# A change to a kernel

A Trainium2 kernel in raw Bass. Each change is traced through the code before it is run; then its result is given, and at the end why.

## The inputs

From the reference program:

~~~python
kernel_name = 'mk_perceiver_d2_seqx_r4_52f1ef'
~~~

The reference program's inputs, by name, type and shape:

~~~text
x: float32 [8, 64, 256]
ctx_1024: float32 [8, 1024, 256]
mask_BxSxS2_bk0: bool [8, 64, 1024]
L0_xattn_Wq: float32 [256, 256]
L0_xattn_Wkv: float32 [512, 256]
L0_xattn_Wo: float32 [256, 256]
L0_xattn_nbias: float32 [1]
L0_attn_W_B: float32 [256, 256]
L0_attn_b_B: float32 [256]
L0_attn_W_C: float32 [256, 256]
L0_attn_b_C: float32 [256]
L0_attn_W_dt1: float32 [256, 64]
L0_attn_b_dt1: float32 [64]
L0_attn_W_dt2: float32 [64, 256]
L0_attn_b_dt2: float32 [256]
L0_attn_omega_base: float32 [256]
L0_attn_D: float32 [256]
L0_attn_W_out: float32 [256, 256]
L0_attn_b_out: float32 [256]
L0_ffn_q_w: float32 [256, 256]
L0_ffn_q_b: float32 [256]
L0_ffn_k_w: float32 [256, 128]
L0_ffn_k_b: float32 [128]
L0_ffn_v_w: float32 [256, 128]
L0_ffn_v_b: float32 [128]
L0_ffn_o_w: float32 [256, 256]
L0_ffn_o_b: float32 [256]
L0_ffn_router_w: float32 [256, 8]
L0_ffn_router_b: float32 [8]
L0_ffn_w1: float32 [8, 256, 512]
L0_ffn_b1: float32 [8, 512]
L0_ffn_w2: float32 [8, 512, 256]
L0_ffn_b2: float32 [8, 256]
L1_xattn_w_q: float32 [256, 1024]
L1_xattn_w_k: float32 [256, 1024]
L1_xattn_w_v: float32 [256, 1024]
L1_xattn_w_o: float32 [1024, 256]
L1_attn_Wq: float32 [256, 512]
L1_attn_bq: float32 [512]
L1_attn_Wk: float32 [256, 512]
L1_attn_bk: float32 [512]
L1_attn_Wv: float32 [256, 512]
L1_attn_bv: float32 [512]
L1_attn_Wo: float32 [512, 256]
L1_attn_bo: float32 [256]
L1_attn_alpha: float32 [8, 64]
L1_attn_aug_param: float32 [1, 8, 64]
L1_attn_ln_scale: float32 [256]
L1_attn_ln_bias: float32 [256]
L1_ffn_Wg: float32 [256, 8]
L1_ffn_bg: float32 [8]
L1_ffn_W1: float32 [8, 256, 1024]
L1_ffn_b1: float32 [8, 1024]
L1_ffn_W2: float32 [8, 1024, 256]
L1_ffn_b2: float32 [8, 256]
~~~

## The kernel

This version passes the check below. Parts that the changes do not touch are left out, as marked.

~~~python
import concourse.bass as bass
from concourse import mybir
from contextlib import ExitStack
F32 = mybir.dt.float32
F32R = mybir.dt.float32r
BF16 = mybir.dt.bfloat16
U8 = mybir.dt.uint8
ALU = mybir.AluOpType
ACT = mybir.ActivationFunctionType
AX = mybir.AxisListType.X
P = 128
B, T, D = 8, 64, 256
NT = B * T
TT = NT // P
DC = D // P
S = 1024
KT = S // P
# ... lines 18 to 20 left out
def bc(ap, axis, n):
    v = ap.unsqueeze(axis)
    shape = list(v.shape)
    shape[axis] = n
    return v.broadcast_to(shape)
# ... lines 26 to 35 left out
    def step(ins, wait=True):
        count[0] += 1
        ins.then_inc(sem, 1)
        if wait:
            engine.wait_ge(sem, count[0])
    return step
class Core:
# ... lines 43 to 46 left out
        self.xnT = self.sb("xnT", [P, DC, NT])
# ... lines 48 to 54 left out
        self.psum = ctx.enter_context(nc.psum_tensor("ps", [P, 4096], F32))
        self.ps = [self.psum[:, 1024 * i:1024 * i + 1024] for i in range(4)]
    def sb(self, name, shape, dt=F32, ctx=None):
        return (ctx or self.ctx).enter_context(self.nc.sbuf_tensor(name, shape, dt))
    def sem(self, name):
        s = self.nc.alloc_semaphore(name=name)
        self.sems.append(s)
        return s
# ... lines 63 to 68 left out
    def warm(self, bank, count):
        for _ in range(count):
            self.nc.tensor.matmul(self.bank(bank)[:, 0:P], self.ident[:], self.ident[:], start=True, stop=True)
    def bank(self, i):
        return self.ps[i // 2][:, 512 * (i % 2):512 * (i % 2) + 512]
class Norm:
# ... lines 75 to 80 left out
        self.xnT = core.sem(tag + "_xnT_ready")
# ... lines 82 to 115 left out
    def scalar_transposed(self, eng):
        c, nc = self.c, self.c.nc
        eng.wait_ge(self.xnT_psum, TT)
        nc.scalar.copy(c.xnT[:, 0, :], c.bank(0)).then_inc(self.xnT, 1)
    def tensor(self, eng, warm=12):
# ... lines 121 to 128 left out
        eng.wait_ge(self.xnT, DC)
def product3(nc, out, a, b, start, stop, skip=False):
    for n, (i, j) in enumerate(((0, 0), (0, 1), (1, 0))):
        last = nc.tensor.matmul(out, a[i], b[j], start=start and n == 0, stop=stop and n == 2,
                                skip_group_check=skip)
    return last
def xattn0(core, x_d, ctxT_d, maskT_d, wqT_d, wkvT_d, woT_d, nbias_d):
    nc = core.nc
    H, HD = 16, 16
    HC = P // HD
    RT, HR = 4, 2
    NU, NP = 4, 4
    PIECES = 8
    LAST = B * KT
    BIG = 1e30
    with ExitStack() as ctx:
        sb = lambda name, shape, dt=F32: core.sb("a_" + name, shape, dt, ctx)
        sem = lambda name: core.sem("a_" + name)
# ... lines 147 to 160 stand in the diff
        halfmask, pairmask = sb("halfmask", [P, HC // 2]), sb("pairmask", [P, HR])
        mask_u8 = sb("mask_u8", [P, KT, T], U8)
        floor = sb("floor", [P, 1])
        big = sb("big", [P, KT, T])
# ... lines 165 to 173 stand in the diff
        hi_ready, lo_ready = sem("hi_ready"), sem("lo_ready")
        w_hi, w_lo = sem("w_hi"), sem("w_lo")
        cap_ready, floor_ready, mask_read = sem("cap_ready"), sem("floor_ready"), sem("mask_read")
# ... lines 177 to 204 stand in the diff
        def _(pool):
            g = nc.gpsimd
# ... lines 207 to 213 stand in the diff
            step(g.affine_select(out=headmask[:], in_=headmask[:], compare_op=ALU.is_ge, fill=0.0,
# ... lines 215 to 235 stand in the diff
                if n < 4:
                    c, h = n % 2, n // 2
                    if b >= 2:
                        act.wait_ge(s_psum, KT * (b - 1))
                    A.copy(kT[b % 2][:, c, 512 * h:512 * h + 512], bank).then_inc(kv_ready, 1)
# ... lines 241 to 248 stand in the diff
                    act.wait_ge(pv, n - NP + 1)
                A.activation(pr[:, n % NP, :], u[:, n % NU, :], ACT.Square, bias=nb[:],
# ... lines 251 to 257 stand in the diff
                evict(0, n)
# ... lines 259 to 275 stand in the diff
                            squares(n)
# ... lines 277 to 294 stand in the diff
                dve.wait_ge(mask_read, b + 1)
                V.tensor_scalar(cap[b % 2][:], bc(big[:], 2, DC * HR), floor[:], None, ALU.add).then_inc(cap_ready, 1)
            def clamp(n):
                b, k = n // KT, n % KT
                dve.wait_ge(s_psum, 2 * (n // 2) + 2)
# ... lines 300 to 303 left out
                side = slice(256 * (n % 2), 256 * (n % 2) + 256)
                V.scalar_tensor_tensor(u[:, n % NU, :].rearrange("p (r w) -> p r w", r=RT),
                                       core.psum[:, 0:2048].rearrange("p (r w) -> p r w", r=RT)[:, :, side], floor[:],
# ... lines 307 to 339 stand in the diff
                for j in range(KT // 2):
                    for i in range(2):
                        n = KT * b + 2 * j + 2 + i
                        if n < LAST:
                            clamp(n)
                    if j == 0 and b > 0:
# ... lines 346 to 357 stand in the diff
            w2 = (wkv_hi, wkv_lo)
            def piece(b, n):
                m = PIECES * b + n
                c2 = (ctx_hi[b % 2], ctx_lo[b % 2])
                bank = core.bank(4 + n % 2)
                if n == 0:
                    pe.wait_ge(lo_ready, DC * (b + 1))
                if m >= 2:
                    pe.wait_ge(kv_ready, m - 1)
# ... lines 367 to 377 left out
                last.then_inc(kv_psum, 1)
            def scores(n):
                b, k = n // KT, n % KT
                if k == 0:
                    pe.wait_ge(kv_ready, PIECES * b + 4)
                    pe.wait_ge(qd_ready, DC * (b + 1))
                if n >= 2:
                    pe.wait_ge(u_ready, 2 * (n // 2))
                for c in range(DC):
                    first = 256 * (n % 2) + P * c
                    for r in range(RT):
                        rows = slice(32 * r, 32 * r + 32)
                        last = t.matmul(core.bank(r)[:, first:first + P],
                                        kT[b % 2][rows, c, k * P:(k + 1) * P],
                                        qd[b % 2][rows, c, :, :].rearrange("p h t -> p (h t)"), start=True, stop=True)
                last.then_inc(s_psum, 1)
# ... lines 394 to 416 stand in the diff
                piece(0, n)
# ... lines 418 to 424 stand in the diff
                                    start=k == 0, stop=k == DC - 1)
# ... lines 426 to 428 left out
            for b in range(B):
                for j in range(KT // 2):
                    n = KT * b + 2 * j
                    for i in range(2):
                        if n + 2 + i < LAST:
# ... lines 434 to 450 stand in the diff
    fit = np.polynomial.chebyshev.Chebyshev.fit(e, np.log1p(e) / e, 10, domain=[0, 1])
# ... lines 452 to 457 left out
def memory0(core, a):
# ... lines 459 to 463 left out
    HALVES = 2
    with ExitStack() as ctx:
        sb = lambda name, shape, dt=F32: core.sb("b_" + name, shape, dt, ctx)
# ... lines 467 to 473 stand in the diff
        lead, factors = log1p_factors()
# ... lines 475 to 479 left out
        phi, turns, sn, cs, half = wide("phi"), wide("turns"), wide("sn"), wide("cs"), wide("half")
        content, cr, ci, mr, mi = wide("content"), wide("cr"), wide("ci"), wide("mr"), wide("mi")
# ... lines 482 to 487 stand in the diff
        ez_abs, ez_ready, square_ready = sem("ez_abs"), sem("ez_ready"), sem("square_ready")
# ... lines 489 to 493 left out
        y_psum, base_ready, x_out = sem("y_psum"), sem("base_ready"), sem("x_out")
        norm = Norm(core, "b")
        x, xn, xnT = core.x, core.xn, core.xnT
        part = lambda v, h: v[:, 2 * h:2 * h + 2, :]
        sums = lambda i, h: core.bank(i + h).rearrange("p (j d) -> p j d", d=D)
# ... lines 499 to 513 stand in the diff
            step = stepper(pool, pool_step)
            g.memset(t1[RANK:RANK + 1, :], 1.0).then_inc(rows_ready, 1)
            pool.wait_ge(rows_ready, 1)
            g.memset(ones[:], 1.0).then_inc(rows_ready, 1)
            pool.wait_ge(rows_ready, 2)
            for i, (shift_i, _) in enumerate(factors):
                g.memset(shift[:, i:i + 1], shift_i * gain).then_inc(const, 1)
            g.memset(one[:], 1.0).then_inc(const, 1)
            step(g.memset(tri[:], 1.0))
            step(g.affine_select(out=tri[:], in_=tri[:], compare_op=ALU.is_ge, fill=0.0, base=0,
                                 pattern=[[1, P]], channel_multiplier=-1))
            g.memset(tri[0:T, T:P], 0.0).then_inc(rows_ready, 1)
# ... lines 526 to 528 left out
            step(g.tensor_tensor(base[:], xn[:], bc(skip[:], 1, TT), ALU.mult))
            g.tensor_tensor(base[:], base[:], x[:], ALU.add).then_inc(base_ready, 1)
        @block.scalar
        def _(act):
            A = nc.scalar
            norm.scalar(act)
            A.activation(dummy[:], core.ident[:, 0:1], ACT.Exp)
            act.wait_ge(dt_in, 64)
            act.wait_ge(t1_psum, 1)
            A.activation(t1[0:RANK, :], core.bank(2)[0:RANK, :], ACT.Identity, bias=bdt1[:]).then_inc(t1_ready, 1)
            act.wait_ge(const, len(factors) + 1)
# ... lines 540 to 545 stand in the diff
                for i in range(len(factors)):
                    A.activation(part(square[i], h), part(ez, h), ACT.Square, bias=shift[:, i:i + 1],
                                 scale=gain).then_inc(square_ready, 1)
            for h in range(HALVES):
                act.wait_ge(r_ready, h + 1)
                A.activation(part(sn, h), part(phi, h), ACT.Sin).then_inc(sn_ready, 1)
                A.activation(part(half, h), part(phi, h), ACT.Sin, scale=0.5).then_inc(half_ready, 1)
                act.wait_ge(half_ready, h + 1)
                A.activation(part(half, h), part(half, h), ACT.Square).then_inc(half_squared, 1)
                act.wait_ge(half_squared, h + 1)
                A.activation(part(cs, h), part(half, h), ACT.Identity, bias=one[:], scale=-2.0).then_inc(cs_ready, 1)
            for h in range(HALVES):
                act.wait_ge(retT_psum, h + 1)
                A.copy(retT[:, :, 2 * P * h:2 * P * h + 2 * P],
                       core.bank(2 + h).rearrange("p (c n) -> p c n", c=DC)).then_inc(retT_ready, 1)
        @block.vector
        def _(dve):
# ... lines 563 to 565 left out
            def softplus(h):
# ... lines 567 to 571 left out
                V.tensor_tensor(part(poly, h), part(poly, h), bc(omega[:], 1, 2), ALU.mult).then_inc(w_ready, 1)
# ... lines 573 to 584 left out
            def real(h):
                dve.wait_ge(cs_ready, h + 1)
                V.tensor_tensor(part(cr, h), part(content, h), part(cs, h), ALU.mult).then_inc(cr_ready, 1)
            def retrieve(h):
# ... lines 589 to 593 left out
                dve.wait_ge(c_psum, h + 1)
                V.tensor_tensor(part(mr, h), sums(6, h), part(mr, h), ALU.mult).then_inc(ret_ready, 1)
            norm.vector(dve, step)
            dve.wait_ge(e_in, 32)
            for h in range(HALVES):
                dve.wait_ge(ez_abs, h + 1)
                step(V.tensor_scalar(part(relu, h), sums(0, h), 0.0, None, ALU.max), False)
            softplus(0)
            softplus(1)
            for h in range(HALVES):
                dve.wait_ge(b_psum, h + 1)
                step(V.tensor_tensor(part(content, h), sums(4, h), part(xn, h), ALU.mult), h == 1)
# ... lines 606 to 614 left out
            for h in range(HALVES):
                dve.wait_ge(y_psum, h + 1)
                V.tensor_tensor(part(x, h), part(base, h), sums(0, h), ALU.add).then_inc(x_out, 1)
        @block.tensor
        def _(pe):
# ... lines 620 to 629 stand in the diff
                return last
            norm.tensor(pe)
            pe.wait_ge(dt_in, 64)
            for c in range(DC):
# ... lines 634 to 667 stand in the diff
                    for j in range(2):
                        last = t.transpose(core.bank(2 + h)[:, P * (2 * c + j):P * (2 * c + j) + P],
                                           mr[:, 2 * h + j, c * P:(c + 1) * P], core.ident[:])
                last.then_inc(retT_psum, 1)
# ... lines 672 to 686 stand in the diff
        sb = lambda name, shape: core.sb(tag + name, shape, F32, ctx)
# ... lines 688 to 694 left out
        sem = lambda name: core.sem(tag + "_gate_" + name)
        self.inn, self.const = sem("in"), sem("const")
        self.logits, self.shifted, self.exp = sem("logits"), sem("shifted"), sem("exp")
        self.weights, self.wT_psum, self.wT_ready = sem("weights"), sem("wT_psum"), sem("wT_ready")
    def sync(self, sp, w, b):
        sp.dma_start(self.rw[:], w.rearrange("(c p) e -> p c e", p=P)).then_inc(self.inn, 16)
        sp.dma_start(self.rb[:], b.partition_broadcast(P)).then_inc(self.inn, 16)
    def gpsimd(self, step):
        g = self.c.nc.gpsimd
        step(g.memset(self.tri[:], 1.0))
        g.affine_select(out=self.tri[:], in_=self.tri[:], compare_op=ALU.is_gt, fill=0.0, base=0,
                        pattern=[[1, E], [-1, E]], channel_multiplier=0).then_inc(self.const, 1)
    def vector(self, dve, step):
        V = self.c.nc.vector
        p, w = self.p, self.w
        dve.wait_ge(self.const, 1)
# ... lines 711 to 715 left out
        V.tensor_tensor(p[:], p[:], bc(self.mx[:], 2, E), ALU.subtract).then_inc(self.shifted, 1)
# ... lines 717 to 728 left out
        last = V.scalar_tensor_tensor(w[:], self.rank[:], float(self.top), p[:], ALU.is_lt, ALU.mult)
# ... lines 730 to 738 left out
    def scalar(self, act):
        A = self.c.nc.scalar
# ... lines 741 to 750 left out
class Experts:
    LAG, RH, RG = 2, 4, 4
    def __init__(self, core, ctx, tag, gate, hidden, func, in_ready, in_count):
# ... lines 754 to 756 left out
        sb = lambda name, shape, dt=F32: core.sb(tag + name, shape, dt, ctx)
        NF, HF = self.NF, self.NF // 2
# ... lines 759 to 767 left out
        sem = lambda name: core.sem(tag + "_" + name)
        self.b_in = sem("b_in")
# ... lines 770 to 779 left out
    def load(self, sp, e, i, w1_d, w2_d):
        rows = self.HF * P
        one = slice(e, e + 1) if isinstance(e, int) else bass.ds(e, 1)
        if i < 2:
            src = w1_d[one, :, i * rows:(i + 1) * rows].rearrange("o (c p) f -> (o p) c f", p=P)
            dst = self.w1[i]
        else:
            src = w2_d[one, (i - 2) * rows:(i - 1) * rows, :].rearrange("o (f p) d -> (o p) f d", p=P)
# ... lines 788 to 819 left out
    def high(self, act, e, i):
        raw, (hi, _) = self.parts()[i]
        NF, HF = self.NF, self.HF
# ... lines 823 to 829 left out
    def scalar(self, act, inT):
        A, NF = self.c.nc.scalar, self.NF
        def body(e):
            for f in range(NF):
# ... lines 834 to 836 left out
                bias = self.b1[:, e, f:f + 1] if isinstance(e, int) else self.b1[:, bass.ds(e, 1), f]
                A.activation(self.h[:, f % self.RH, :], self.c.bank(f % 4), self.func,
                             bias=bias).then_inc(self.h_ready, 1)
# ... lines 840 to 854 left out
        V, x = self.c.nc.vector, self.c.x
# ... lines 856 to 970 left out
def ffn0(core, a):
    nc = core.nc
    H, HD = 16, 8
    HP = H // 2
    with ExitStack() as ctx:
        sem = lambda name: core.sem("c_" + name)
# ... lines 977 to 981 left out
        x, xn, xnT = core.x, core.xn, core.xnT
# ... lines 983 to 985 left out
            wo, bo = sb("wo", [P, D]), sb("bo", [P, DC])
            bq, bk, bv = sb("bq", [P, 1]), sb("bk", [P, 1]), sb("bv", [P, P])
            headmask = sb("headmask", [P, H])
            qT, kT = sb("qT", [P, NT]), sb("kT", [P, NT])
# ... lines 990 to 992 left out
            pr = sb("pr", [P, 2, H, T])
            pT = sb("pT", [P, 2, HP * P])
            ao, aoT = sb("ao", [P, TT, H, HD]), sb("aoT", [P, NT])
            w_in, const, pool_step, dve_step = sem("w_in"), sem("const"), sem("pool_step"), sem("dve_step")
            qk_psum, v_psum, qk_ready, kd_dve, kd_pool, vd_ready = (sem("qk_psum"), sem("v_psum"), sem("qk_ready"),
                                                                    sem("kd_dve"), sem("kd_pool"), sem("vd_ready"))
            s_psum, s_shifted, p_ready, pT_psum, pT_ready = (sem("s_psum"), sem("s_shifted"), sem("p_ready"),
                                                             sem("pT_psum"), sem("pT_ready"))
# ... lines 1001 to 1153 left out
def xattn1(core, a):
    nc = core.nc
    H, HD = 16, 64
    HP = H // 2
    NG = HP // 2
    x, xn, xnT = core.x, core.xn, core.xnT
    with ExitStack() as ctx:
# ... lines 1161 to 1177 left out
            w_in, wk_hi, wk_lo = sem("w_in"), sem("wk_hi"), sem("wk_lo")
            q_psum, q_hi, q_lo = sem("q_psum"), sem("q_hi"), sem("q_lo")
            c_psum, c_act, c_dve, dve_step = sem("c_psum"), sem("c_act"), sem("c_dve"), sem("dve_step")
# ... lines 1181 to 1242 left out
        wv, wo = core.sb("g_wv", [P, DC, H * HD], F32, ctx), core.sb("g_wo", [P, HP, D], F32, ctx)
        v_in = core.sem("g_w_in")
        with ExitStack() as inner:
            sb = lambda name, shape, dt=F32: core.sb("f_" + name, shape, dt, inner)
            sem = lambda name: core.sem("f_" + name)
            NPR = 2
            cN = [sb("cN_" + n, [P, KT, D], F32R) for n in ("hi", "lo")]
            qb = [sb("qb_" + n, [P, DC, H * T], F32R) for n in ("hi", "lo")]
            pr = sb("pr", [P, NPR, S])
# ... lines 1252 to 1254 left out
            s_psum, max_ready, exp_ready, recip, p_ready = (sem("s_psum"), sem("max_ready"), sem("exp_ready"),
                                                            sem("recip"), sem("p_ready"))
# ... lines 1257 to 1301 left out
                def queries(b, half):
                    cols = slice(HALF * P * half, HALF * P * (half + 1))
                    nc.scalar.copy(qb[0][:, :, cols], queries_of(b, half)).then_inc(qb_hi, 1)
# ... lines 1305 to 1359 left out
                def queries(b, half):
                    cols = slice(HALF * P * half, HALF * P * (half + 1))
                    dve.wait_ge(qb_hi, 2 * b + half + 1)
                    nc.vector.tensor_tensor(qb[1][:, :, cols], queries_of(b, half), qb[0][:, :, cols].bitcast(F32),
                                            ALU.subtract).then_inc(qb_lo, 1)
# ... lines 1365 to 1416 left out
                def transposes(b, p):
                    pe.wait_ge(p_ready, HP * b + p + 1)
                    wait_if_positive(pe, pT_lo, HP * b + p)
                    for k in range(KT):
                        last = nc.tensor.transpose(core.ps[2][:, k * P:(k + 1) * P],
                                                   pr[:, p % NPR, k * P:(k + 1) * P], core.ident[:])
                    last.then_inc(pT_psum, 1)
# ... lines 1424 to 1455 left out
            oT = sb("oT", [P, HP, NT])
            v_psum, oT_act, oT_dve, y_psum, x_out = (sem("v_psum"), sem("oT_act"), sem("oT_dve"), sem("y_psum"),
                                                     sem("x_out"))
# ... lines 1459 to 1497 left out
def attn1(core, a, mixture):
    nc = core.nc
    H, HD = 8, 64
    HC = H * HD // P
    EPS = 1e-6
    Y_BANKS = (0, 1, 6, 7)
    x, xn, xnT = core.x, core.xn, core.xnT
    with ExitStack() as ctx:
        sb = lambda name, shape, dt=F32: core.sb("h_" + name, shape, dt, ctx)
        sem = lambda name: core.sem("h_" + name)
        wq, wk, wv = (sb(n, [P, DC, H * HD]) for n in ("wq", "wk", "wv"))
        wo = sb("wo", [P, HC, D])
# ... lines 1510 to 1521 left out
        w_in, const, pool_step, dve_step = sem("w_in"), sem("const"), sem("pool_step"), sem("dve_step")
        q_in, k_in, v_in, o_in, end_in = sem("q_in"), sem("k_in"), sem("v_in"), sem("o_in"), sem("end_in")
        q_psum, k_psum, v_psum = sem("q_psum"), sem("k_psum"), sem("v_psum")
        state, x_biased = sem("state"), sem("x_biased")
        decay_ready, q_ready, prod_ready, v_ready, sig_ready = (sem("decay_ready"), sem("q_ready"),
                                                                sem("prod_ready"), sem("v_ready"),
                                                                sem("sig_ready"))
        s_psum, shifted, exp_ready, at_ready = sem("s_psum"), sem("shifted"), sem("exp_ready"), sem("at_ready")
        atT_psum, atT_ready, row_psum, o_ready = (sem("atT_psum"), sem("atT_ready"), sem("row_psum"),
                                                  sem("o_ready"))
        y_psum, out_ready, x_out, rest_ready = sem("y_psum"), sem("out_ready"), sem("x_out"), sem("rest_ready")
# ... lines 1533 to 1641 left out
            def project(w, first_bank, done, read, start, end):
                for c in range(start, end):
                    if c >= 2:
                        pe.wait_ge(read, c - 1)
                    for i in range(DC):
                        last = t.matmul(core.bank(first_bank + c % 2), w[:, i, c * P:(c + 1) * P], xnT[:, i, :],
                                        start=i == 0, stop=i == DC - 1)
                    last.then_inc(done, 1)
# ... lines 1650 to 1679 left out
class Routed:
# ... lines 1681 to 1689 left out
        sb = lambda name, shape, dt=F32: core.sb(tag + name, shape, dt, ctx)
# ... lines 1691 to 1696 left out
        self.rows = sb("_rows", [P, self.NB])
        self.order, self.first = sb("_order", [P, E]), sb("_first", [P, E])
        self.steps, self.index = sb("_steps", [P, self.EXTRA]), sb("_index", [P, self.EXTRA])
        self.tri, self.one = sb("_tri", [P, P], BF16), sb("_one", [P, P], BF16)
        self.eye, self.ones = sb("_eye", [P, P], BF16), sb("_ones", [P, P])
        sem = lambda name: core.sem(tag + "_" + name)
        self.gate_in, self.b_in, self.const = sem("gate_in"), sem("b_in"), sem("const")
# ... lines 1704 to 1727 left out
        step = stepper(pool, self.pool_step)
# ... lines 1729 to 1738 left out
        g.affine_select(out=self.tri[:], in_=self.tri[:], compare_op=ALU.is_gt, fill=0.0, base=0,
                        pattern=[[1, P]], channel_multiplier=-1).then_inc(self.const, 1)
        step(g.memset(self.eye[:], 0.0))
        g.affine_select(out=self.eye[:], in_=self.eye[:], compare_op=ALU.not_equal, fill=1.0, base=0,
                        pattern=[[-1, P]], channel_multiplier=1).then_inc(self.const, 1)
    def run(self):
        core, nc, norm, tag = self.c, self.c.nc, self.norm, self.tag
        x, xn, xnT = core.x, core.xn, core.xnT
        NB, NG, NF, RING, EXTRA = self.NB, self.NG, self.NF, self.RING, self.EXTRA
        with ExitStack() as ctx:
# ... lines 1749 to 1776 left out
            y_psum, y_hi, y_lo, placed, b1x_in = (sem("y_psum"), sem("y_hi"), sem("y_lo"), sem("placed"),
                                                  sem("b1x_in"))
            x_out, stored = sem("x_out"), sem("stored")
# ... lines 1780 to 1806 left out
            def _(act):
# ... lines 1808 to 1818 left out
                for k in range(NB + 1):
                    if k < NB:
# ... lines 1821 to 1824 left out
                        for f in range(NF):
                            if f % 4 == 0:
                                act.wait_ge(h_psum, 2 * k + f // 4 + 1)
                            bias = self.b1[:, k, f:f + 1] if k < E else self.b1x[:, k - E, f:f + 1]
# ... lines 1829 to 1916 left out
            def _(pe):
# ... lines 1918 to 1964 left out
                def output(k):
                    pe.wait_ge(self.w2_in[k % RING], 16 * (k // RING) + 16)
                    pe.wait_ge(h_ready, NF * (k + 1))
                    if k >= 1:
                        pe.wait_ge(y_lo, k)
                    for f in range(NF):
                        last = t.matmul(y_bank[:, 0:D], h[k % 2][:, f, :], self.w2[k % RING][:, f, :], start=f == 0,
                                        stop=f == NF - 1)
                    last.then_inc(y_psum, 1)
# ... lines 1974 to 1989 left out
                for j in range(TT):
                    t.matmul(acc(j), mineT[:, j * P:(j + 1) * P], self.b2[:], start=j % 2 == 0, stop=False,
                             skip_group_check=True)
# ... lines 1993 to 2007 left out
def program(nc, a, out):
    with ExitStack() as ctx:
        core = Core(nc, ctx)
        xattn0(core, a["x"], a["ctxT"], a["maskT"], a["L0_xattn_Wq"], a["L0_xattn_Wkv"], a["L0_xattn_Wo"],
# ... lines 2012 to 2017 left out
def layout(inputs):
    import numpy as np
    a = {k: np.asarray(v) for k, v in inputs.items()}
    ctx, mask = a.pop("ctx_1024"), a.pop("mask_BxSxS2_bk0")
# ... lines 2022 to 2029 stand in the diff
    for n in ("L0_ffn_o_b", "L0_ffn_q_b", "L0_ffn_k_b", "L0_ffn_b1", "L1_ffn_b1", "L1_attn_bq", "L1_attn_bk", "L1_attn_bv",
              "L1_attn_alpha", "L1_attn_aug_param"):
        a[n] = a[n].reshape(-1, P).T
    a["L0_attn_b_dt1"] = a["L0_attn_b_dt1"].reshape(-1, 1)
    return {k: np.ascontiguousarray(v) for k, v in a.items()}
def kernel(**inputs):
# ... lines 2036 to 2044 left out
    return r.results[0]["out_x"].reshape(B, T, D)
~~~

## The check

Each version is built for the chip and then run in the instruction-level simulator with its race detector on. The run must end, and the outputs must be finite and agree with the reference within bounds. A version can fail by a data race, a semaphore race, a deadlock, NaN or inf, wrong values, a read of memory that it has not written, or a refusal by the build. The simulator fills memory that was never written with NaN and refuses most reads of bytes that still belong to an earlier tile.

## Change 1, to the kernel above

~~~diff
--- before.py
+++ after.py
@@ -147,14 +147,14 @@
         wq = sb("wq", [P, DC, D])
         wkv = sb("wkv", [P, DC, 2 * D])
         wkv_hi, wkv_lo = sb("wkv_hi", [P, DC, 2 * D], F32R), sb("wkv_lo", [P, DC, 2 * D], F32R)
-        wo = sb("wo", [P, DC, D])
+        wo = sb("wo", [P, 4, D])
         nb = sb("nb", [P, 1])
         ctxT = sb("ctxT", [P, DC, S])
         ctx_hi = [sb(f"ctx_hi{i}", [P, DC, S], F32R) for i in range(2)]
         ctx_lo = [sb(f"ctx_lo{i}", [P, DC, S], F32R) for i in range(2)]
         kT = [sb(f"kT{i}", [P, DC, S]) for i in range(2)]
-        v = [sb(f"v{i}", [P, KT, D]) for i in range(2)]
-        ones = sb("ones", [P, 32])
+        v = [sb(f"v{i}", [P, KT, H, 2 * HD]) for i in range(2)]
+        spread = sb("spread", [P, 4, 32])
         qT = sb("qT", [P, DC, NT])
         qd = [sb(f"qd{i}", [P, DC, HR, T]) for i in range(2)]
         headmask = sb("headmask", [P, HC])
@@ -165,9 +165,8 @@
         cap = [sb(f"cap{i}", [P, KT, DC * HR, T]) for i in range(2)]
         u = sb("u", [P, NU, H * T])
         pr = sb("pr", [P, NP, H * T])
-        part, den = sb("part", [P, DC, T]), sb("den", [P, DC, T])
-        num, den_part = sb("num", [P, DC, T]), sb("den_part", [P, DC, T])
-        oT = sb("oT", [P, DC, B, T])
+        num, den = sb("num", [P, 4, T]), sb("den", [P, 4, T])
+        oT = sb("oT", [P, 4, B, T])
         x_in, wkv_in, w_in, const = sem("x_in"), sem("wkv_in"), sem("w_in"), sem("const")
         pool_step, dve_step = sem("pool_step"), sem("dve_step")
         ctx_in, mask_in = [sem(f"ctx{c}_in") for c in range(DC)], sem("mask_in")
@@ -177,28 +176,34 @@
         q_psum, q_ready, qd_ready = sem("q_psum"), sem("q_ready"), sem("qd_ready")
         kv_psum, kv_ready = sem("kv_psum"), sem("kv_ready")
         s_psum, u_ready, p_ready, pv = sem("s_psum"), sem("u_ready"), sem("p_ready"), sem("pv")
+        num_ready, den_psum, wo_in = sem("num_ready"), sem("den_psum"), sem("wo_in")
+        v_ones, wo_zero, ident_ready = sem("v_ones"), sem("wo_zero"), sem("ident_ready")
         o_ready, y_psum, x_out = sem("o_ready"), sem("y_psum"), sem("x_out")
         norm = Norm(core, "a")
         ident, x = core.ident, core.x
         block = ctx.enter_context(nc.Block())
         @block.sync
         def _(sp):
-            def load_context(b):
-                for c in range(DC):
-                    sp.dma_start(ctxT[:, c, :], ctxT_d[b, c * P:(c + 1) * P, :]).then_inc(ctx_in[c], 16)
+            def load_chunk(b, c):
+                sp.dma_start(ctxT[:, c, :], ctxT_d[b, c * P:(c + 1) * P, :]).then_inc(ctx_in[c], 16)
             def load_mask(b):
                 sp.dma_start(mask_u8[:], maskT_d[b, :, :].rearrange("p (k t) -> p k t", t=T)).then_inc(mask_in, 16)
             sp.dma_start(wkv[:], wkvT_d.rearrange("(c p) o -> p c o", p=P)).then_inc(wkv_in, 16)
-            load_context(0)
+            for c in range(DC):
+                load_chunk(0, c)
             sp.dma_start(x[:], x_d.rearrange("(j p) d -> p j d", p=P)).then_inc(x_in, 16)
             sp.dma_start(wq[:], wqT_d.rearrange("(c p) o -> p c o", p=P)).then_inc(w_in, 16)
             sp.dma_start(nb[:], nbias_d.partition_broadcast(P)).then_inc(w_in, 16)
             load_mask(0)
-            sp.dma_start(wo[:], woT_d.rearrange("(c p) o -> p c o", p=P)).then_inc(w_in, 16)
+            sp.wait_ge(wo_zero, 1)
+            for j in range(4):
+                sp.dma_start(wo[32 * j:32 * j + HD, :, :], woT_d[HD * j:HD * j + HD, :].rearrange(
+                    "d (i o) -> d i o", o=D)).then_inc(wo_in, 16)
             for b in range(1, B):
-                sp.wait_ge(hi_ready, DC * b)
-                sp.wait_ge(lo_ready, DC * b)
-                load_context(b)
+                for c in range(DC):
+                    sp.wait_ge(hi_ready, DC * (b - 1) + c + 1)
+                    sp.wait_ge(lo_ready, DC * (b - 1) + c + 1)
+                    load_chunk(b, c)
                 sp.wait_ge(mask_read, b)
                 load_mask(b)
         @block.gpsimd
@@ -207,7 +212,7 @@
             step = stepper(pool, pool_step)
             step(g.memset(ident[:], 0.0))
             g.affine_select(out=ident[:], in_=ident[:], compare_op=ALU.not_equal, fill=1.0, base=0,
-                            pattern=[[-1, P]], channel_multiplier=1).then_inc(const, 1)
+                            pattern=[[-1, P]], channel_multiplier=1).then_inc(ident_ready, 1)
             step(g.memset(headmask[:], 1.0))
             step(g.affine_select(out=headmask[:], in_=headmask[:], compare_op=ALU.is_ge, fill=0.0,
                                  base=0, pattern=[[-HD, HC]], channel_multiplier=1))
@@ -215,21 +220,26 @@
                                  base=HD - 1, pattern=[[HD, HC]], channel_multiplier=-1))
             step(g.tensor_tensor(halfmask[:], headmask[:, 0:HC // 2], headmask[:, HC // 2:HC], ALU.add))
             g.tensor_tensor(pairmask[:], halfmask[:, 0:2], halfmask[:, 2:4], ALU.add).then_inc(const, 1)
-            g.memset(ones[:], 1.0).then_inc(const, 1)
-            for b in range(1, B):
-                for c in range(DC):
-                    pool.wait_ge(hi_ready, DC * b + c + 1)
-                    g.tensor_tensor(ctx_lo[b % 2][:, c, :], ctxT[:, c, :], ctx_hi[b % 2][:, c, :].bitcast(F32),
-                                    ALU.subtract).then_inc(lo_ready, 1)
+            step(g.memset(spread[:], 0.0))
+            g.affine_select(out=spread[:], in_=spread[:], compare_op=ALU.not_equal, fill=1.0, base=-HD,
+                            pattern=[[-32, 4], [0, 32]], channel_multiplier=1).then_inc(const, 1)
+            g.memset(wo[:], 0.0).then_inc(wo_zero, 1)
+            for i in range(2):
+                g.memset(v[i][:, :, :, HD:2 * HD], 1.0).then_inc(v_ones, 1)
         @block.scalar
         def _(act):
             A = nc.scalar
-            def split(b):
-                for c in range(DC):
-                    act.wait_ge(ctx_in[c], 16 * b + 16)
-                    if b >= 2:
-                        act.wait_ge(kv_psum, PIECES * (b - 1))
-                    A.copy(ctx_hi[b % 2][:, c, :], ctxT[:, c, :]).then_inc(hi_ready, 1)
+            def split(b, c):
+                act.wait_ge(ctx_in[c], 16 * b + 16)
+                if b >= 2:
+                    act.wait_ge(kv_psum, PIECES * (b - 1))
+                A.copy(ctx_hi[b % 2][:, c, :], ctxT[:, c, :]).then_inc(hi_ready, 1)
+            def queries(b):
+                if b >= 2:
+                    act.wait_ge(s_psum, KT * (b - 1))
+                for g in range(HR):
+                    A.activation(qd[b % 2][:, :, g, :], qT[:, :, b * T:(b + 1) * T], ACT.Copy,
+                                 scale=pairmask[:, g:g + 1]).then_inc(qd_ready, 1)
             def evict(b, n):
                 act.wait_ge(kv_psum, PIECES * b + n + 1)
                 bank = core.bank(4 + n % 2)
@@ -241,8 +251,14 @@
                 else:
                     if b >= 2:
                         act.wait_ge(pv, KT * (b - 1))
-                    A.copy(v[b % 2][:, 2 * (n - 4):2 * (n - 4) + 2, :],
-                           bank.rearrange("p (k d) -> p k d", k=2)).then_inc(kv_ready, 1)
+                    A.copy(v[b % 2][:, 2 * (n - 4):2 * (n - 4) + 2, :, 0:HD],
+                           bank.rearrange("p (k h d) -> p k h d", k=2, h=H)).then_inc(kv_ready, 1)
+            def numerators(b):
+                act.wait_ge(pv, KT * (b + 1))
+                if b >= 1:
+                    act.wait_ge(o_ready, b)
+                A.copy(num[:], core.bank(6 + b % 2)[:, 0:256].rearrange("p (h t) -> p h t", t=T)
+                       ).then_inc(num_ready, 1)
             def squares(n):
                 act.wait_ge(u_ready, n + 1)
                 if n >= NP:
@@ -251,7 +267,8 @@
                              scale=HD ** -0.5).then_inc(p_ready, 1)
             act.wait_ge(wkv_in, 16)
             A.copy(wkv_hi[:], wkv[:]).then_inc(w_hi, 1)
-            split(0)
+            for c in range(DC):
+                split(0, c)
             evict(0, 0)
             norm.scalar_std(act)
             for n in range(1, 4):
@@ -259,17 +276,23 @@
             norm.scalar_transposed(act)
             evict(0, 4)
             evict(0, 5)
-            split(1)
+            for c in range(DC):
+                split(1, c)
             evict(0, 6)
             evict(0, 7)
             for c in range(DC):
                 act.wait_ge(q_psum, c + 1)
                 A.copy(qT[:, c, :], core.bank(2 + c)).then_inc(q_ready, 1)
-            act.wait_ge(w_in, 48)
+            act.wait_ge(const, 1)
+            act.wait_ge(q_ready, DC)
+            queries(0)
+            act.wait_ge(w_in, 32)
             squares(0)
             squares(1)
             for b in range(B):
                 for j in range(KT // 2):
+                    if j == 0 and b > 0:
+                        numerators(b - 1)
                     for i in range(2):
                         n = KT * b + 2 * j + 2 + i
                         if n < LAST:
@@ -277,18 +300,19 @@
                     if b + 1 < B:
                         evict(b + 1, 2 * j)
                         evict(b + 1, 2 * j + 1)
-                    if j == 1 and b + 2 < B:
-                        split(b + 2)
+                    if j in (1, 2) and b + 2 < B:
+                        split(b + 2, j - 1)
+                    if j == 1 and b + 1 < B:
+                        queries(b + 1)
+            numerators(B - 1)
         @block.vector
         def _(dve):
             V = nc.vector
             step = stepper(dve, dve_step)
-            def queries(b):
-                if b >= 2:
-                    dve.wait_ge(s_psum, KT * (b - 1))
-                for c in range(DC):
-                    V.tensor_tensor(qd[b % 2][:, c, :, :], bc(qT[:, c, b * T:(b + 1) * T], 1, HR),
-                                    bc(pairmask[:], 2, T), ALU.mult).then_inc(qd_ready, 1)
+            def remainder(b, c):
+                dve.wait_ge(hi_ready, DC * b + c + 1)
+                V.tensor_tensor(ctx_lo[b % 2][:, c, :], ctxT[:, c, :], ctx_hi[b % 2][:, c, :].bitcast(F32),
+                                ALU.subtract).then_inc(lo_ready, 1)
             def limits(b):
                 dve.wait_ge(mask_in, 16 * b + 16)
                 V.tensor_scalar(big[:], mask_u8[:], -BIG, BIG, ALU.mult, ALU.add).then_inc(mask_read, 1)
@@ -307,33 +331,23 @@
                                        bc(cap[b % 2][:, k, :, :].rearrange("p h t -> p (h t)"), 1, RT), ALU.max,
                                        ALU.min).then_inc(u_ready, 1)
             def normalize(b):
-                dve.wait_ge(pv, KT * (b + 1))
-                half = lambda i: core.bank(6 + b % 2)[:, 256 * i:256 * i + 256].rearrange(
-                    "p (c g t) -> p c g t", c=DC, g=2)
-                o, d = half(0), half(1)
-                step(V.tensor_scalar(part[:], o[:, :, 1, :], pairmask[:, 1:2], None, ALU.mult), False)
-                step(V.tensor_scalar(den_part[:], d[:, :, 1, :], pairmask[:, 1:2], 1e-32, ALU.mult, ALU.add))
-                step(V.scalar_tensor_tensor(num[:], o[:, :, 0, :], pairmask[:, 0:1], part[:], ALU.mult,
-                                            ALU.add), False)
-                step(V.scalar_tensor_tensor(den[:], d[:, :, 0, :], pairmask[:, 0:1], den_part[:], ALU.mult,
-                                            ALU.add))
+                dve.wait_ge(den_psum, b + 1)
+                step(V.tensor_scalar(den[:], core.bank(6 + b % 2)[:, 256:512].rearrange("p (h t) -> p h t", t=T), 1e-32,
+                                     None, ALU.add))
                 step(V.reciprocal(den[:], den[:]))
                 V.tensor_tensor(oT[:, :, b, :], num[:], den[:], ALU.mult).then_inc(o_ready, 1)
             dve.wait_ge(w_hi, 1)
             V.tensor_tensor(wkv_lo[:], wkv[:], wkv_hi[:].bitcast(F32), ALU.subtract).then_inc(w_lo, 1)
             for c in range(DC):
-                dve.wait_ge(hi_ready, c + 1)
-                V.tensor_tensor(ctx_lo[0][:, c, :], ctxT[:, c, :], ctx_hi[0][:, c, :].bitcast(F32),
-                                ALU.subtract).then_inc(lo_ready, 1)
+                remainder(0, c)
             dve.wait_ge(x_in, 16)
             norm.vector_norm(dve, step, x, core.xn, LN_EPS, norm.xn)
             norm.vector_transposed(dve)
-            dve.wait_ge(w_in, 48)
+            dve.wait_ge(w_in, 32)
             step(V.tensor_scalar(floor[:], nb[:], -float(HD ** 0.5), None, ALU.mult))
             limits(0)
-            dve.wait_ge(const, 3)
-            dve.wait_ge(q_ready, DC)
-            queries(0)
+            for c in range(DC):
+                remainder(1, c)
             clamp(0)
             clamp(1)
             for b in range(B):
@@ -346,12 +360,13 @@
                         normalize(b - 1)
                     if j == 1 and b + 1 < B:
                         limits(b + 1)
-                        queries(b + 1)
+                    if j in (2, 3) and b + 2 < B:
+                        remainder(b + 2, j - 2)
             normalize(B - 1)
             for j in range(2):
                 dve.wait_ge(y_psum, j + 1)
                 V.tensor_tensor(x[:, 2 * j:2 * j + 2, :], x[:, 2 * j:2 * j + 2, :],
-                                core.bank(2 + j).rearrange("p (j d) -> p j d", d=D), ALU.add).then_inc(x_out, 1)
+                                core.bank(4 + j).rearrange("p (j d) -> p j d", d=D), ALU.add).then_inc(x_out, 1)
         @block.tensor
         def _(pe):
             t = nc.tensor
@@ -394,23 +409,37 @@
             def outputs(n):
                 b, k = n // KT, n % KT
                 bank = core.bank(6 + b % 2)
-                prob = pr[:, n % NP, :].rearrange("p (r c n) -> p r c n", r=RT, c=DC)
+                prob = pr[:, n % NP, :].rearrange("p (r c g t) -> p r c g t", r=RT, c=DC, g=2)
                 pe.wait_ge(p_ready, n + 1)
                 if k == 0:
+                    if b < 2:
+                        pe.wait_ge(v_ones, b + 1)
                     pe.wait_ge(kv_ready, PIECES * b + 8)
                     if b >= 2:
                         pe.wait_ge(o_ready, b - 1)
                 for c in range(DC):
-                    for j in range(4):
-                        quarter = slice(32 * j, 32 * j + 32)
-                        t.matmul(bank[quarter, P * c:P * c + P], v[b % 2][:, k, P * c + 32 * j:P * c + 32 * j + 32],
-                                 prob[:, j, c, :], start=k == 0 and c == 0, stop=k == KT - 1,
-                                 skip_group_check=True)
-                for j in range(4):
-                    last = t.matmul(bank[32 * j:32 * j + 32, 2 * P:4 * P], ones[:],
-                                    prob[:, j, :, :].rearrange("p c n -> p (c n)"), start=False, stop=k == KT - 1, skip_group_check=True)
+                    for g in range(2):
+                        col = T * (2 * c + g)
+                        for j in range(4):
+                            last = t.matmul(bank[32 * j:32 * j + 32, col:col + T], v[b % 2][:, k, 8 * c + 2 * j + g, :],
+                                            prob[:, j, c, g, :], start=k == 0 and c == 0 and g == 0,
+                                            stop=k == KT - 1, skip_group_check=True)
                 last.then_inc(pv, 1)
-            pe.wait_ge(const, 3)
+            def denominators(b):
+                if b == 0:
+                    pe.wait_ge(const, 2)
+                pe.wait_ge(num_ready, b + 1)
+                t.matmul(core.bank(6 + b % 2)[:, 256:512], spread[:].rearrange("p j m -> p (j m)"),
+                         num[:].rearrange("p h t -> p (h t)"), start=True, stop=True).then_inc(den_psum, 1)
+            def project(j):
+                pe.wait_ge(o_ready, 2 * j + 2)
+                for i in range(4):
+                    last = t.matmul(core.bank(4 + j // 2)[:, D * (j % 2):D * (j % 2) + D],
+                                    oT[:, i, 2 * j:2 * j + 2, :].rearrange("p b q -> p (b q)"), wo[:, i, :],
+                                    start=i == 0, stop=i == 3)
+                if j % 2:
+                    last.then_inc(y_psum, 1)
+            pe.wait_ge(ident_ready, 1)
             core.warm(7, 20)
             pe.wait_ge(w_lo, 1)
             for n in range(4):
@@ -418,7 +447,7 @@
             norm.tensor(pe, 0)
             for n in range(4, PIECES):
                 piece(0, n)
-            pe.wait_ge(w_in, 48)
+            pe.wait_ge(w_in, 32)
             for c in range(DC):
                 for k in range(DC):
                     last = t.matmul(core.bank(2 + c), wq[:, k, c * P:(c + 1) * P], core.xnT[:, k, :],
@@ -434,17 +463,19 @@
                             scores(n + 2 + i)
                     outputs(n)
                     outputs(n + 1)
+                    if j == 0 and b > 0:
+                        denominators(b - 1)
                     if b + 1 < B:
                         piece(b + 1, 2 * j)
                         piece(b + 1, 2 * j + 1)
-            pe.wait_ge(o_ready, B)
-            for j in range(TT):
-                for c in range(DC):
-                    last = t.matmul(core.bank(2 + j // 2)[:, D * (j % 2):D * (j % 2) + D],
-                                    oT[:, c, 2 * j:2 * j + 2, :].rearrange("p b q -> p (b q)"), wo[:, c, :],
-                                    start=c == 0, stop=c == DC - 1)
-                if j % 2:
-                    last.then_inc(y_psum, 1)
+                    else:
+                        if j == 0:
+                            pe.wait_ge(wo_in, 64)
+                            pe.wait_ge(kv_ready, PIECES * B)
+                        if j < 3:
+                            project(j)
+            denominators(B - 1)
+            project(TT - 1)
 def log1p_factors():
     import numpy as np
     e = (np.cos(np.pi * (np.arange(128) + 0.5) / 128) + 1) / 2
@@ -467,7 +498,7 @@
         sem = lambda name: core.sem("b_" + name)
         wB, wC, wout = sb("wB", [P, DC, D]), sb("wC", [P, DC, D]), sb("wout", [P, DC, D])
         wdt1, wdt2, bdt1 = sb("wdt1", [P, DC, RANK]), sb("wdt2", [RANK + 1, D]), sb("bdt1", [RANK, 1])
-        bB, bC, bout = sb("bB", [1, D]), sb("bC", [1, D]), sb("bout", [1, D])
+        rows = sb("rows", [1, 3, 2, D])
         omega, skip = sb("omega", [P, D]), sb("skip", [P, D])
         tri, ones, one, dummy = sb("tri", [P, P]), sb("ones", [1, P]), sb("one", [P, 1]), sb("dummy", [P, 1])
         t1 = sb("t1", [RANK + 1, NT])
@@ -482,6 +513,7 @@
         retT = sb("retT", [P, DC, NT])
         base = sb("base", [P, TT, D])
         dt_in, e_in, b_in, c_in, o_in = sem("dt_in"), sem("e_in"), sem("b_in"), sem("c_in"), sem("o_in")
+        rows_in = sem("rows_in")
         const, rows_ready, pool_step, dve_step = sem("const"), sem("rows_ready"), sem("pool_step"), sem("dve_step")
         t1_psum, t1_ready, z_psum, b_psum, c_psum = (sem("t1_psum"), sem("t1_ready"), sem("z_psum"), sem("b_psum"),
                                                      sem("c_psum"))
@@ -499,15 +531,17 @@
         block = ctx.enter_context(nc.Block())
         @block.sync
         def _(sp):
+            for i, src in enumerate(("B", "C", "out")):
+                for j in range(2):
+                    sp.dma_start(rows[:, i, j, :], a["L0_attn_b_" + src].partition_broadcast(1)).then_inc(rows_in, 16)
             sp.dma_start(wdt1[:], a["L0_attn_W_dt1"].rearrange("(c p) o -> p c o", p=P)).then_inc(dt_in, 16)
             sp.dma_start(wdt2[0:RANK, :], a["L0_attn_W_dt2"]).then_inc(dt_in, 16)
             sp.dma_start(wdt2[RANK:RANK + 1, :], a["L0_attn_b_dt2"].partition_broadcast(1)).then_inc(dt_in, 16)
             sp.dma_start(bdt1[:], a["L0_attn_b_dt1"]).then_inc(dt_in, 16)
             for dst, src in ((skip, "D"), (omega, "omega_base")):
                 sp.dma_start(dst[:], a["L0_attn_" + src].partition_broadcast(P)).then_inc(e_in, 16)
-            for w, b, src, done in ((wB, bB, "B", b_in), (wC, bC, "C", c_in), (wout, bout, "out", o_in)):
+            for w, src, done in ((wB, "B", b_in), (wC, "C", c_in), (wout, "out", o_in)):
                 sp.dma_start(w[:], a["L0_attn_W_" + src].rearrange("(c p) o -> p c o", p=P)).then_inc(done, 16)
-                sp.dma_start(b[:], a["L0_attn_b_" + src].partition_broadcast(1)).then_inc(done, 16)
         @block.gpsimd
         def _(pool):
             g = nc.gpsimd
@@ -540,6 +574,7 @@
             for h in range(HALVES):
                 act.wait_ge(z_psum, h + 1)
                 A.activation(part(ez, h), sums(0, h), ACT.Abs).then_inc(ez_abs, 1)
+            for h in range(HALVES):
                 act.wait_ge(ez_abs, h + 1)
                 A.activation(part(ez, h), part(ez, h), ACT.Exp, scale=-1.0).then_inc(ez_ready, 1)
                 act.wait_ge(ez_ready, h + 1)
@@ -620,10 +655,14 @@
             t = nc.tensor
             def tile(i, j):
                 return core.bank(i + j // 2)[:, D * (j % 2):D * (j % 2) + D]
-            def project(first, w, b, j):
+            def bias(bank, i):
+                t.matmul(core.bank(bank), ones[:], rows[:, i, :, :].rearrange("o j d -> o (j d)"), start=True,
+                         stop=False, skip_group_check=True)
+            def project(first, lhsT, w, j):
                 for c in range(DC):
-                    t.matmul(tile(first, j), xnT[:, c, j * P:(j + 1) * P], w[:, c, :], start=c == 0, stop=False)
-                return t.matmul(tile(first, j), ones[:], b[:], start=False, stop=True)
+                    last = t.matmul(tile(first, j), lhsT[:, c, j * P:(j + 1) * P], w[:, c, :], start=False,
+                                    stop=c == DC - 1, skip_group_check=True)
+                return last
             def running(first, v, h):
                 for j in (2 * h, 2 * h + 1):
                     last = t.matmul(tile(first, j), tri[:], v[:, j, :], start=True, stop=True)
@@ -634,34 +673,35 @@
                 last = t.matmul(core.bank(2)[0:RANK, :], wdt1[:, c, :], xnT[:, c, :], start=c == 0, stop=c == DC - 1)
             last.then_inc(t1_psum, 1)
             pe.wait_ge(rows_ready, 3)
-            core.warm(7, 6)
+            pe.wait_ge(rows_in, 96)
+            for h in range(HALVES):
+                bias(4 + h, 0)
+                bias(6 + h, 1)
             pe.wait_ge(t1_ready, 1)
             for j in range(TT):
                 last = t.matmul(tile(0, j), t1[:, j * P:(j + 1) * P], wdt2[:], start=True, stop=True)
                 if j % 2:
                     last.then_inc(z_psum, 1)
-            pe.wait_ge(b_in, 32)
+            pe.wait_ge(b_in, 16)
             for j in range(TT):
-                last = project(4, wB, bB, j)
+                last = project(4, xnT, wB, j)
                 if j % 2:
                     last.then_inc(b_psum, 1)
-            core.warm(6, 8)
+            pe.wait_ge(c_in, 16)
+            for j in range(TT):
+                last = project(6, xnT, wC, j)
+                if j % 2:
+                    last.then_inc(c_psum, 1)
             for h in range(HALVES):
                 pe.wait_ge(w_ready, h + 1)
                 running(2, poly, h).then_inc(phi_psum, 1)
-            pe.wait_ge(c_in, 32)
-            for j in range(TT):
-                last = project(6, wC, bC, j)
-                if j % 2:
-                    last.then_inc(c_psum, 1)
-            core.warm(0, 8)
+            core.warm(0, 20)
             for h in range(HALVES):
                 pe.wait_ge(ci_ready, h + 1)
                 running(4, ci, h).then_inc(mi_psum, 1)
                 pe.wait_ge(cr_ready, h + 1)
                 running(0, cr, h).then_inc(mr_psum, 1)
-            core.warm(2, 16)
-            pe.wait_ge(o_in, 32)
+            pe.wait_ge(o_in, 16)
             def transposes(h):
                 pe.wait_ge(ret_ready, h + 1)
                 for c in range(DC):
@@ -672,15 +712,12 @@
             def output(h):
                 pe.wait_ge(retT_ready, h + 1)
                 for j in (2 * h, 2 * h + 1):
-                    t.matmul(tile(0, j), ones[:], bout[:], start=True, stop=False)
-                    for c in range(DC):
-                        last = t.matmul(tile(0, j), retT[:, c, j * P:(j + 1) * P], wout[:, c, :], start=False,
-                                        stop=c == DC - 1)
+                    last = project(0, retT, wout, j)
                 last.then_inc(y_psum, 1)
-            transposes(0)
-            output(0)
-            transposes(1)
-            output(1)
+            for h in range(HALVES):
+                transposes(h)
+                bias(h, 2)
+                output(h)
 class Gate:
     def __init__(self, core, ctx, tag, top, scale):
         self.c, self.top, self.scale, self.tag = core, top, scale, tag
@@ -2022,8 +2059,9 @@
     a["x"] = a["x"].reshape(NT, D)
     a["ctx"], a["ctxT"] = ctx, ctx.transpose(0, 2, 1)
     a["maskT"] = mask.reshape(B, T, KT, P).transpose(0, 3, 2, 1).reshape(B, P, KT * T)
-    for n in ("Wq", "Wkv", "Wo"):
+    for n in ("Wq", "Wkv"):
         a["L0_xattn_" + n] = a["L0_xattn_" + n].T
+    a["L0_xattn_Wo"] = a["L0_xattn_Wo"].T.reshape(2, 4, 2, 16, D).transpose(1, 3, 0, 2, 4).reshape(64, 4 * D)
     a["L0_ffn_q_w"] = a["L0_ffn_q_w"].reshape(D, 16, 2, 8)[:, :, 0, :].reshape(D, P)
     a["L0_ffn_q_b"] = a["L0_ffn_q_b"].reshape(16, 2, 8)[:, 0, :].reshape(P)
     a["L1_xattn_w_k"] = a["L1_xattn_w_k"].T
~~~

### Trace

**Step 1. The diff in order.**
- xattn0 buffers: `wo` becomes [P,4,D], each `v` [P,KT,H,32]; `spread` replaces `ones`; `num`, `den` are [P,4,T]; `oT` is [P,4,B,T].
- Semaphores added: `num_ready`, `den_psum`, `wo_in`, `v_ones`, `wo_zero`, `ident_ready`.
- sync: context loads per chunk; `wo` in four DMAs after `wo_zero`.
- gpsimd: builds `spread`, zeroes `wo`, fills the ones half of `v`; loses `ctx_lo`.
- scalar: gains `queries` and `numerators`, split per chunk.
- vector: gains `remainder`; `normalize` is shorter; the final add reads banks 4 and 5.
- tensor: `outputs` per head, `denominators`, `project` to banks 4 and 5.
- memory0: `rows` and `rows_in`; full-bank `bias` matmuls in 4 to 7 and 0, 1; C projection earlier; warms changed; Abs loop split.
- layout: Wo permuted to [64, 4*D].

**Step 2. Space.** Growth is 16 KiB (`v`), 2 KiB (`wo`), 4 KiB (`oT`) and 384 bytes. The xattn0 buffers shown, with x, xn and xnT, come to about 185 KiB per partition against about 208 usable. There is room, though some Core lines are left out.

**Step 3. Reduced counts.** `w_in` has `wq` and `nb`: 32, matching all three waits. `const` gets `pairmask` (1) and `spread` (2), both from gpsimd in order; scalar waits 1, tensor waits 2. The identity has `ident_ready`, awaited before `core.warm(7, 20)`. `wo_in` reaches 4 x 16 = 64. In memory0 `rows_in` is 6 x 16 = 96, while `b_in`, `c_in`, `o_in` carry one DMA each, matching 16. `dt_in` stays 64.

**Step 4. Head indices.** Scores put row group r, chunk c, half g at `u` as (r c g t), which is head 8c+2r+g. `outputs` takes `prob[:, j, c, g, :]` with `v[..., 8c+2j+g, :]`: the same head. The result is 32 partitions at 32j, columns 64(2c+g): 16 numerators, then 16 copies of the denominator from the ones half. Eviction views the bank as `(k h d)`, 2x16x16, giving `v[..., 0:HD]`. Shapes agree.

**Step 5. `spread`.** With `not_equal`, fill lands where -16 + p - 32j = 0, at p = 32j+16. That row holds the quadrant's denominator, so `denominators` broadcasts `num[32j+16]` over partitions 32j to 32j+31. Each column h stays itself. The division is correct; in rows 16 to 31 it yields about 1, or 0 when all is masked, always finite. `wo` is zero there by `g.memset(wo[:], 0.0)`, which SP awaits before its DMAs.

**Step 6. Wo layout.** Reshape (c, j, g, d, o), transposed to (j, d, c, g, o): row 16j+d, column (2c+g)D+o. SP places rows 16j..16j+15 at partitions 32j; `wo[:, i, :]` with i = 2c+g meets `oT[:, i]`. It matches.

**Step 7. Accumulate bits in banks 6 and 7.** Does the single start at c=g=0 break other columns? It clears the bank in quadrant j; the other three (c,g) columns find clear bits and overwrite at k=0, then add. `denominators` starts a group in columns 256:512 and clears bits again, but the Trainium skill's PSUM page says only bits are cleared, not data, and `num` is already copied after `pv` reached 8(b+1). The next use of the bank, batch b+2, waits `o_ready` b+1, after `normalize(b)`. No collision: scalar reads before `num_ready`, tensor writes after it, vector reads after `den_psum`.

**Step 8. `num` and `den` reuse.** `numerators(b)` waits `o_ready` b, which follows vector's last read, and through `den_psum` follows tensor's read. Vector's read of `num` is covered by `den_psum`, itself after `num_ready`. The write of `den` for b+1 sits behind `den_psum`, hence behind `o_ready` b+1. Ordered.

**Step 9. `ctx_lo` on vector.** `remainder(b+2, c)` waits `hi_ready` 2(b+2)+c+1; that split waited `kv_psum` 8(b+1), so pieces of batch b are done with both halves of that slot. `load_chunk(b, c)` waits both counts 2(b-1)+c+1, so chunk c of `ctxT` is free. Each counter has one incrementing engine.

**Step 10. Deadlock, first trips.** Scalar blocks in `split(1, 0)` for SP; SP needs `wo_zero`, `hi_ready` 1, `lo_ready` 1, all earlier. SP's chunk 1 needs counts of 2, and `mask_read` 1 comes from `limits(0)`, before vector's `remainder(1, 0)`. Scalar continues to `queries(0)`, which raises `qd_ready` to 2, the count `scores(0)` wants.

**Step 11. Middle trip, b=3.** Scalar j=0: `numerators(2)` needs `pv` 24; `outputs(23)` needs `squares(23)`, issued in b=2, j=2. Tensor j=0: scores 26, 27 need `u_ready` 26 from vector's previous j=3; `outputs(24)` needs `kv_ready` 32 and `o_ready` 2, both earlier; `denominators(2)` then has `num_ready` 3. Vector: clamps 26, 27, then `normalize(2)`. At j=2 `remainder(5, 0)` needs scalar's j=1 split, which follows evicts of pieces issued on tensor at j=1 with no later vector work. `queries(4)` at j=1 needs `s_psum` 24, already issued in b=2. No cycle.

**Step 12. Last trip, b=7.** `project(0..2)` want `o_ready` 2, 4, 6; `normalize(5)` has run. Banks 4 and 5 were evicted, by `kv_ready` 64. `denominators(7)` follows scalar's final `numerators`; `project(3)` wants 8. `y_psum` rises after j=1 and j=3, and vector reads banks 4 and 5. Consistent.

**Step 13. `v` and `qd`.** Ones and values occupy disjoint bytes; tensor waits `v_ones` 1 and 2 for b=0 and 1, and evictions never touch the ones. `qd` is written by `ACT.Copy` with a [P,1] scale, an operand ACTIVATE takes; `const` 1 covers `pairmask`.

**Step 14. memory0 banks.** `bias` writes 512 columns with start, so all bits are set; `project` with start=False adds. No warm hits 4 to 7 afterwards. `warm(0, 20)` follows `w_ready` 2, after Abs and max read the logits. `bias(h, 2)` follows `ret_ready` h+1, after `retrieve(h)`, whose middle lines are left out. `running(4, ...)` overwrites only after `ci_ready`, as the content read is earlier on vector. C moved ahead needs only `c_in` and banks 6, 7.

**Step 15. memory0 scalar.** The split loop raises `ez_abs` to 2 before the first Exp; `softplus` waits only for later counts, and tensor supplies both halves of z without needing Exp. No cycle.

**Step 16. Weighing.** No fault was followed to a failure. The riskiest new access is tensor's `denominators` write into the live output bank, closed by `pe.wait_ge(num_ready, b + 1)` and, for reuse, by `pe.wait_ge(o_ready, b - 1)`. Residual doubt lies in the omitted lines and the group check on the shared banks. The forecast is a pass.

Verdict before the run: it passes the check (chance of passing: 86 in 100).

### Result

The version passed the check.

## Why change 1 passed

A near version failed with a data race:

~~~text
PsumBankConflict: PSUM bank conflict (core 0): DVE READ(ps) and the earlier PE WRITE(ps) both use PSUM bank 1, partitions 0-31, and nothing orders them: the earlier instruction is PE instruction #2252 and engine DVE is only synchronized with PE instructions through #2246.
Prior Instruction I-3718 :  PE Matmult out=[dt.float32@ps_set+512:[[4096, 128], [1, 512]]] in=[dt.float32@b_rows_set+1024:[[1536, 1], [1, 512]], dt.float32@b_ones_set:[[128, 1], [1, 128]]] start_tensor_calc=True stop_tensor_calc=False tile_size=(32, 128) tile_position=(0, 0) 
[cut]
~~~

From that version to this one:

~~~diff
--- before.py
+++ after.py
@@ -656,8 +656,7 @@
             def tile(i, j):
                 return core.bank(i + j // 2)[:, D * (j % 2):D * (j % 2) + D]
-            def bias(first, i):
-                for h in range(HALVES):
-                    t.matmul(core.bank(first + h), ones[:], rows[:, i, :, :].rearrange("o j d -> o (j d)"), start=True,
-                             stop=False, skip_group_check=True)
+            def bias(bank, i):
+                t.matmul(core.bank(bank), ones[:], rows[:, i, :, :].rearrange("o j d -> o (j d)"), start=True,
+                         stop=False, skip_group_check=True)
             def project(first, lhsT, w, j):
                 for c in range(DC):
@@ -676,6 +675,7 @@
             pe.wait_ge(rows_ready, 3)
             pe.wait_ge(rows_in, 96)
-            bias(4, 0)
-            bias(6, 1)
+            for h in range(HALVES):
+                bias(4 + h, 0)
+                bias(6 + h, 1)
             pe.wait_ge(t1_ready, 1)
             for j in range(TT):
@@ -715,9 +715,8 @@
                     last = project(0, retT, wout, j)
                 last.then_inc(y_psum, 1)
-            transposes(0)
-            bias(0, 2)
-            output(0)
-            transposes(1)
-            output(1)
+            for h in range(HALVES):
+                transposes(h)
+                bias(h, 2)
+                output(h)
 class Gate:
     def __init__(self, core, ctx, tag, top, scale):
~~~

The easiest break is the full-bank output bias in memory0. `bias(h, 2)` writes 512 columns of bank h with `start=True`, while `running(0, cr, h)` has left sums there that the vector engine reads. `transposes(h)` waits `pe.wait_ge(ret_ready, h + 1)`, and `retrieve(h)` raises `ret_ready` in its last multiply. So bank 0 is written after retrieve(0) and bank 1 after retrieve(1); the next vector read of bank h waits `y_psum`.

The near version's `bias` looped over both halves. Its call `bias(0, 2)` stood after `transposes(0)`, so it wrote bank 1 with only `ret_ready` 1 awaited. The message names that matmul: output `ps_set+512` (bank 1), input `b_rows_set+1024` (the third bias row). The vector read of bank 1 is likely in `retrieve(1)`; its middle lines are left out. The rule, from the PSUM page and the message, is that two engines' accesses to one bank and quadrant must be ordered. Beyond the conflict, that write could overwrite sums not yet read; wrong values were not run.

The earlier kernel wrote only `tile(0, j)` for j of half h, after `transposes(h)`. The same pairing of halves protected it.

On a chip. No chip run of this version is shown, and a pass in the simulator leaves that open.

The trace in hindsight. Right. Step 14 decided it: "`bias(h, 2)` follows `ret_ready` h+1, after `retrieve(h)`". That is the ordering the near version lacked for bank 1, although step 16 ranked `denominators` as the riskier access. Recounted: 16 + 2 + 4 KiB and 384 bytes of growth, about 185 KiB with x, xn and xnT, `rows_in` 96, `wo_in` 64, and the counts for b=3 and b=7. Steps 14 and 15 lean on left-out vector lines in `retrieve` and `softplus`. The pass settles step 2's doubt about space and, in the simulator, step 16's about the group check on shared banks.

To carry over. When several per-tile bias matmuls are merged into one full-bank write, list every bank it now covers and check that the wait before it covers the other engine's last read of each bank, half by half.
